# A change to a kernel

A Trainium2 kernel in raw Bass. Each change is traced through the code before it is run; then its result is given, and at the end why.

## The inputs

From the reference program:

~~~python
kernel_name = 'mk_gnn_preln_d4_gnn_r32_2cb539'
~~~

The reference program's inputs, by name, type and shape:

~~~text
x: float32 [3125, 128]
src: int32 [50000]
dst: int32 [50000]
edge_weight: float32 [50000]
L0_gnn_weight: float32 [128, 128]
L0_gnn_bias: float32 [128]
L1_gnn_Wl: float32 [128, 128]
L1_gnn_bl: float32 [128]
L1_gnn_Wr: float32 [128, 128]
L1_gnn_br: float32 [128]
L2_gnn_gat_W0: float32 [8, 128, 16]
L2_gnn_gat_a0_src: float32 [8, 16]
L2_gnn_gat_a0_dst: float32 [8, 16]
L2_gnn_gat_W1: float32 [8, 128, 128]
L2_gnn_gat_a1_src: float32 [8, 128]
L2_gnn_gat_a1_dst: float32 [8, 128]
L2_gnn_gcn_W0: float32 [128, 128]
L2_gnn_gcn_W1: float32 [128, 128]
L3_gnn_t: float32 [10, 128]
L3_gnn_init_weight: float32 [1, 128, 128]
L3_gnn_root_weight: float32 [1, 1, 128, 128]
L3_gnn_bias: float32 [1, 1, 1, 128]
~~~

## The kernel

This version passes the check below. Parts that the changes do not touch are left out, as marked.

~~~python
from contextlib import ExitStack
import concourse.bass as bass
from concourse import mybir
F32, BF16 = mybir.dt.float32, mybir.dt.bfloat16
F32R = mybir.dt.float32r
I32, U32, I16 = mybir.dt.int32, mybir.dt.uint32, mybir.dt.int16
ALU = mybir.AluOpType
ACT = mybir.ActivationFunctionType
AX_X = mybir.AxisListType.X
AX_XY = mybir.AxisListType.XY
P = 128
D = 128
N = 3125
NB = -(-N // P)
NP = NB * P
E = 50000
NC = 392
WIN = 16
H = 8
BC = 8
NBATCH = NC // BC
BIG = 1e30
STEPS = 10
GUARD = 5000
WORDS = 53200
CW = NB * NP // 2
# ... lines 27 to 32 left out
        self.sem, self.n = sem, 0
# ... lines 34 to 41 left out
        self.sem, self.base = sem, base
    def at(self, n):
        return self.base + n
class Signal:
    def __init__(self, sem):
        self.sem, self.end = sem, 0
# ... lines 48 to 56 left out
        self.c0 = c0
# ... lines 58 to 74 left out
    def __init__(self, at, word, end=WORDS):
        self.at, self.word, self.end = at, word, end
# ... lines 77 to 88 left out
def build(nc, a, out):
    ctx = ExitStack()
    with ctx:
        sem = lambda name: ctx.enter_context(nc.semaphore(name))
# ... lines 93 to 96 left out
        def at(word, shape, dt=F32, parts=P):
            n = 1
            for s in shape:
                n *= s
            w = n if dt in (F32, I32, U32) else -(-n // 2)
            assert word + w <= WORDS, (word, w)
            v = arena[0:parts, word:word + w]
            if dt != F32:
                v = v.bitcast(dt)
            if len(shape) == 2:
                v = v.rearrange("p (a b) -> p a b", b=shape[1])
            if len(shape) == 3:
                v = v.rearrange("p (a b c) -> p a b c", b=shape[1], c=shape[2])
            return v
# ... lines 111 to 128 left out
        ident = wide[:, P:2 * P]
# ... lines 130 to 232 left out
        def setup():
# ... lines 234 to 243 left out
            ends, ends_i, behind = s0.get([NB - 1]), s0.get([NB - 1], I32), s0.get([NB - 1])
# ... lines 245 to 406 left out
        l1_product, l1_evicted, l1_agg, l1_degrees = (sem(f"l1_{v}") for v in ("product", "evicted", "agg", "degrees"))
# ... lines 408 to 416 left out
        low_at = keep_end + NP
# ... lines 418 to 441 left out
        NODES = [Node(b) for b in range(NB)]
        FIRST_LATE = next(b for b in range(NB) if NODES[b].slot + 32 > NC)
        QUARTERS = [(b, q) for b in range(FIRST_LATE) for q in range(NLOW // QUAD)]
        def layer0_edges(early):
# ... lines 446 to 474 left out
            LAST = max(NC + 3, max(n.slot for n in NODES) + 17)
# ... lines 476 to 509 left out
            def dve(e):
# ... lines 511 to 528 left out
                def marks(g):
                    c0 = g * BC
# ... lines 531 to 534 left out
                def weigh(g):
                    c0 = g * BC
# ... lines 537 to 568 left out
                def high(n):
                    e.wait_ge(l1_h_made, n.b + 1)
                    ready[n.b] = do(e.tensor_copy(part_of(n.b, 0), Hh[n.k]))
# ... lines 572 to 579 left out
                def low(n):
                    e.wait_ge(own, ready[n.b])
                    e.tensor_tensor(part_of(n.b, 2), R1, part_of(n.b, 1), ALU.subtract).then_inc(l1_split, 1)
# ... lines 583 to 664 left out
            def act(e):
# ... lines 666 to 670 left out
                for c in range(LAST + 1):
# ... lines 672 to 679 left out
                    if 3 <= c < NC + 3:
# ... lines 681 to 689 left out
                        e.activation(first.of(ACC0, j), windows_in(j)[:, 0, 0:WIN], ACT.Copy).then_inc(l0_acc, 1)
# ... lines 691 to 694 left out
                    if c in take_at:
# ... lines 696 to 700 left out
                        e.activation(CT[i % 2], banks[:, 7, :].bitcast(BF16)[:, 0:QUAD * P], ACT.Copy, scale=LARGE, accum_out=indeg_in[:, q, b:b + 1]).then_inc(l1_evicted, 1)
# ... lines 702 to 765 left out
        def layer1_sums(begin, early):
            early.weights = node_weights.use(early.landed)
            AHEAD = 6
# ... lines 769 to 779 left out
            turned_in = lambda t: banks[:, (3, 7)[t % 2], :].bitcast(BF16)
# ... lines 781 to 800 left out
            def pe(e):
                def turn(t):
                    s0, b, q = late[t]
                    if t < 2:
                        e.wait_ge(l1_evicted, base)
                        e.wait_ge(early.added.sem, early.added.at(NB))
                    else:
                        e.wait_ge(l1_evicted, base + t - 1)
                    for s in range(q if s0 == ONE else QUAD):
                        block = C[:, ONE, (b + s) * P:(b + s + 1) * P] if s0 == ONE else C[:, s0 + q * QUAD + s, b * P:(b + 1) * P]
                        x = e.transpose(turned_in(t)[:, s * P:(s + 1) * P], block, identb)
                    x.then_inc(l1_turned, 1)
# ... lines 813 to 835 left out
            def act(e):
                begin(e)
                for t, (s0, b, q) in enumerate(late):
# ... lines 839 to 849 left out
                    if t == first_done:
                        for k in range(NLOW // QUAD):
                            e.wait_ge(l1_product, base + first_done - 2 + k)
                            e.activation(at(agg_at + k * QUAD * P, [QUAD * P]), banks[:, 4 + k, :], ACT.Copy).then_inc(l1_agg, 1)
                    if t == single_done:
                        e.wait_ge(l1_product, base + single_done)
                        e.activation(agg_of(ONE), banks[:, 4, 0:P], ACT.Copy).then_inc(l1_agg, 1)
                for k in range(NLOW // QUAD):
                    e.wait_ge(l1_product, base + len(late) - 2 + k)
                    e.activation(at(keep_end + k * QUAD * P, [QUAD * P]), banks[:, k, :], ACT.Copy).then_inc(l1_agg, 1)
# ... lines 860 to 880 left out
        def layer1_nodes(begin):
# ... lines 882 to 930 left out
            def act(e):
                begin(e)
                for g, (b0, n) in enumerate(groups()):
# ... lines 934 to 937 left out
                    e.activation(Ht[k][:, 0:n * P], banks[:, 6 + k, 0:n * P], ACT.Copy).then_inc(copied.sem, 1)
# ... lines 939 to 983 left out
        def layer1_tables(begin, early):
# ... lines 985 to 1067 left out
            def act(e):
                def copy_rows(g):
# ... lines 1070 to 1073 left out
                    e.activation(Ht[g % 2][:, 0:n * P], banks[:, 6, 0:n * P], ACT.Copy).then_inc(copied.sem, 1)
# ... lines 1075 to 1088 left out
                def tables(g):
# ... lines 1090 to 1093 left out
                    e.activation(H2t[g % 2][:, 0:n * P], banks[:, 7, 0:n * P], ACT.Copy).then_inc(n1_copied, 1)
                    for b in range(b0, b0 + n):
                        e.wait_ge(n1_table, b + 1)
                        e.activation(T0[:, b, :], banks[:, 4 + b % 2, 0:ROW], ACT.Copy).then_inc(n1_rows, 1)
# ... lines 1098 to 1191 left out
        def scores(i, turn, Hn, V, ES, space, begin):
# ... lines 1193 to 1198 left out
            def sp(e):
                begin(e)
                e.dma_start(Wg, gat[i]["W"].rearrange("h f k -> f h k")).then_inc(sc_w, 16)
                for j, k in enumerate(("src", "dst")):
                    if j:
                        e.wait_ge(sc_scaled, 2 * turn + 1)
                    e.dma_start(av.rearrange("p h k -> p (h k)"), gat[i][k].rearrange("h k -> (h k)").partition_broadcast(P)).then_inc(sc_a, 16)
            def pe(e):
                begin(e)
                e.wait_ge(sc_vec, turn + 1)
# ... lines 1209 to 1221 left out
            def act(e):
                for g, (b0, n) in enumerate(groups()):
# ... lines 1224 to 1227 left out
                    e.activation(Ht[k][:, 0:n * P], banks[:, 6 + k, 0:n * P], ACT.Copy).then_inc(copied.sem, 1)
            def dve(e):
                begin(e)
                e.wait_ge(sc_w, 16 * (turn + 1))
                for j in range(2):
                    e.wait_ge(sc_a, 32 * turn + 16 * (j + 1))
                    dve_own.settle(e)
                    e.tensor_tensor(pr, Wg, av, ALU.mult).then_inc(sc_scaled, 1)
                    e.wait_ge(sc_scaled, 2 * turn + j + 1)
# ... lines 1237 to 1246 left out
        def layer2_tables0(begin):
            H2 = at(keep_end, [NB, D])
            space = Space(at, keep_end + NP)
            V, ES = space.get([2 * H]), space.get([NB, 2 * H])
# ... lines 1251 to 1271 left out
        def layer2_edges(i, begin, nodes):
# ... lines 1273 to 1313 left out
            before = lambda ring, k: len(range(k, NBATCH, ring)) if i else 0
# ... lines 1315 to 1354 left out
            def dve(e):
# ... lines 1356 to 1359 left out
                def one_hot(b):
                    c0 = b * BC
                    if b >= RO:
                        e.wait_ge(e2_mm, nc0 + c0 + BC - RO * BC)
                    e.tensor_copy(OH[b % RO][:, :, WIN], SHARED[:, c0:c0 + BC])
                    e.tensor_tensor(OH[b % RO][:, :, 0:WIN], iota_w.unsqueeze(1).broadcast_to([P, BC, WIN]),
                                    REL[:, c0:c0 + BC].unsqueeze(2).broadcast_to([P, BC, WIN]), ALU.is_equal).then_inc(e2_onehot, 1)
                    e.wait_ge(e2_dst[b % 2], 16 * (before(2, b % 2) + b // 2 + 1))
# ... lines 1368 to 1412 left out
                def maxima(b):
                    k4, k3, k2 = b % R4, b % R3, b % 2
                    o = banks[0:64, 3, 0:2]
                    c0 = b * BC
                    if b >= R3:
                        e.wait_ge(e2_mm, nc0 + c0 + BC - R3 * BC)
# ... lines 1419 to 1493 left out
            def pe(e):
# ... lines 1495 to 1503 left out
                def turn(b):
                    e.wait_ge(e2_windows, nb0 + b + 1)
                    if b:
                        e.wait_ge(e2_ot, nb0 + b)
                        e.wait_ge(e2_sum, nb0 + b)
                    e.transpose(banks[:, 0, :].bitcast(BF16)[:, 0:P], OHW[b % 2], identb).then_inc(e2_turned, 1)
# ... lines 1510 to 1515 left out
                def turn_logits(b):
# ... lines 1517 to 1519 left out
                    e.transpose(banks[0:64, 2, 0:P], Z[b % 2], ident).then_inc(e2_zt, 1)
# ... lines 1521 to 1535 left out
                def turn_back(b):
# ... lines 1537 to 1539 left out
                    e.transpose(banks[:, 3, P:P + 64], DF[b % 2], ident[0:64, 0:64]).then_inc(e2_back, 1)
# ... lines 1541 to 1580 left out
            def act(e):
# ... lines 1582 to 1586 left out
                def windows_alone(b):
# ... lines 1588 to 1590 left out
                    e.activation(OHW[b % 2].rearrange("p (c w) -> p c w", w=WIN), OH[b % RO][:, :, 0:WIN], ACT.Copy).then_inc(e2_windows, 1)
                def turned(b):
# ... lines 1593 to 1595 left out
                    e.activation(OT[b % 2], banks[:, 0, :].bitcast(BF16)[:, 0:P], ACT.Copy).then_inc(e2_ot, 1)
                def logits_turned(b):
# ... lines 1598 to 1600 left out
                    e.activation(ZT[b % R3], banks[0:64, 2, 0:P], ACT.Copy).then_inc(e2_ztc, 1)
# ... lines 1602 to 1604 left out
                def turned_back(b):
# ... lines 1606 to 1608 left out
                    e.activation(A[b % R3][:, :, 0:H], banks[:, 3, P:P + 64].rearrange("p (c h) -> p c h", h=H), ACT.Copy).then_inc(e2_a, 1)
                def high_part(b):
# ... lines 1611 to 1615 left out
                    e.activation(AP[k3][:, :, 0, :], A[k3], ACT.Copy).then_inc(e2_hi, 1)
                def keep_shared(g):
# ... lines 1618 to 1622 left out
                    e.activation(SHW[g % 2], weights_in(c)[:, WIN:WIN + 1], ACT.Copy).then_inc(e2_kept, 1)
                def store(c):
# ... lines 1625 to 1632 left out
                    e.activation(first.of(acc, c), sums_in(c)[:, :, 0:WIN], ACT.Copy).then_inc(e2_acc, 1)
                    if c:
                        e.wait_ge(e2_sacc, nc0 + c)
                    e.activation(first.of(SACC, c), weights_in(c)[:, 0:WIN], ACT.Copy).then_inc(e2_sacc, 1)
# ... lines 1637 to 1680 left out
        def layer2_nodes0(begin, rows, turn=0):
            K = D // H
            space = Space(at, node_at)
            SV = space.get([NB, H + 1])
            Wg, Wc = space.get([H, K]), space.get([D])
            EX = space.get([NB, D])
            V = at(node_at, [2 * H])
            ES = at(node_at + 2 * H, [NB, 2 * H])
# ... lines 1689 to 1754 left out
        def layer2_mid(begin):
# ... lines 1756 to 1758 left out
            V, ES, SV = space.get([2 * H]), space.get([NB, 2 * H]), space.get([NB, H + 1])
# ... lines 1760 to 1784 left out
            def pe(e):
# ... lines 1786 to 1798 left out
                def turn(g):
                    b0, n = spans[g]
                    e.wait_ge(made.sem, made.at(g + 1))
                    if g >= 2:
                        e.wait_ge(copied.sem, copied.at(g - 1))
                    for q in range(n):
                        x = e.transpose(banks[:, 6 + g % 2, q * P:(q + 1) * P], X1[:, b0 + q, :], ident)
                    x.then_inc(turned.sem, 1)
# ... lines 1807 to 1824 left out
            def act(e):
# ... lines 1826 to 1836 left out
                def copy(g):
# ... lines 1838 to 1842 left out
                    e.activation(HT[k][:, 0:n * P], banks[:, 6 + k, 0:n * P], ACT.Copy).then_inc(copied.sem, 1)
# ... lines 1844 to 1849 left out
            def dve(e):
# ... lines 1851 to 1855 left out
                e.tensor_reduce(V, PR.rearrange("p a (h k) -> p (a h) k", k=D), AX_X, ALU.add).then_inc(sc_vec, 1)
# ... lines 1857 to 1862 left out
                def scale(g):
# ... lines 1864 to 1894 left out
        def layer2_nodes1(begin, rows):
            space = Space(at, node_at)
            SV = space.get([NB, H + 1])
# ... lines 1898 to 1950 left out
                layer_norm_dve(e, ln, X1, X2, Space(at, ln_at)).then_inc(made.sem, 1)
            return Stage(sp=sp, act=act, dve=dve, pe=pe, done=done)
        t_loaded, t_less, t_exp, t_norm, t_spread, t_made = (sem(f"t_{k}") for k in ("loaded", "less", "exp", "norm", "spread", "made"))
        d_scales = sem("d_scales")
        d_rows_in = [sem(f"d_rows_in{k}") for k in range(2)]
        d_rows_kept, d_diagonal, d_tx, d_mm, d_turned, d_summed = (sem(f"d_{k}") for k in ("rows_kept", "diagonal", "tx", "mm", "turned", "summed"))
# ... lines 1957 to 1966 stand in the diff
        tn_at = tb_at + STEPS * D
        TB = at(tb_at, [STEPS, D])
        tn, tm = at(tn_at, [STEPS]), at(tn_at + STEPS, [2])
        end_weights_at = tb_at - 100
        space3 = Space(at, end_weights_at, tb_at + (STEPS - 1) * D)
        end_Wg, end_Wc = space3.get([H, D]), space3.get([D])
        sdeg, dinv, dinvl, dinv2l = (space3.get([NB]) for _ in range(4))
# ... lines 1974 to 1977 left out
        T_even = rounded("counts_even", tiles_at, TILES * HALFW)
        U_parts = rounded("u_parts", U_at, UW)
        def weights_t(begin, bank, room, rows=tuple(range(STEPS))):
# ... lines 1981 to 1992 left out
            def dve(e):
# ... lines 1994 to 2006 left out
                e.tensor_copy(TB[:, rows[0]:, :].rearrange("p k f -> p (k f)"),
                              banks[:, bank:bank + 3, :].rearrange("p a f -> p (a f)")[:, 0:len(rows) * D]).then_inc(t_made, 1)
            return Stage(sp=sp, act=act, dve=dve, pe=pe)
        LAST, HALF = NB - 1, P // 2
# ... lines 2011 to 2015 left out
        def u_part(sb, j, rows=HALF):
            p, w = part_at(sb, j)
            return U_parts[p if sb < LAST else slice(p.start, p.start + rows), w:w + D]
        def u_high(sb, rows=HALF):
            return u_part(sb, 0, rows)
        def rows_of(v, sb, rows=HALF):
            return v if sb < LAST else v[0:rows]
# ... lines 2023 to 2025 left out
        class EndNodes:
            EARLY = NB - 2
# ... lines 2028 to 2063 left out
            def scaled_in(self, h, n, b):
                if b < self.EARLY:
                    return self.sums(h, n, b)
                low = 2 * D + (b - self.EARLY) * D
                return at(U_at, [H + 1, 4 * D])[:, h:h + n, low:low + D]
            def places(self, b, part):
                bank = {NB - 2: (2, 0, 3), NB - 1: (4, 5, 6)}.get(b, (2, 2, 2))[part]
# ... lines 2071 to 2098 left out
            def keep_weights(self, e, b):
                weight_sums, three = self.places(b, 0)
                e.wait_ge(self.product.sem, self.product.at(3 * b + 1))
                e.activation(self.SV[b % 2], weight_sums, ACT.Copy).then_inc(self.raw.sem, 1)
# ... lines 2103 to 2110 left out
            def weigh(self, e, b):
                SV = self.SV[b % 2]
# ... lines 2113 to 2116 left out
            def summed(self, e, b, step):
                do, settle = dve_own.do, lambda: dve_own.settle(e)
                g = self.span_of(b)
                x = self.XB[:, b - self.SPANS[g][0], :]
                heads = lambda h, n: self.scaled_in(h, n, b)
                one = lambda h: heads(h, 1)[:, 0, :]
                if step == 0:
                    self.evicted(e, b, 3)
                settle()
                if step < 2:
                    n = (4, 2)[step]
                    do(e.tensor_tensor(heads(0, n), heads(0, n), heads(n, n), ALU.add))
                if step == 2:
                    do(e.tensor_tensor(one(0), one(0), one(1), ALU.add))
                    settle()
                    do(e.tensor_tensor(one(0), one(0), one(H), ALU.max))
                if step == 3:
                    e.wait_ge(self.x_in.sem, self.x_in.at(16 * (g + 1)))
                    e.tensor_tensor(x, x, one(0), ALU.add).then_inc(self.added.sem, 1)
                    e.wait_ge(self.added.sem, self.added.at(b + 1))
                    do(e.bn_stats(self.stats[b % 2], x))
                if step == 4:
                    do(e.bn_aggr(self.mv[:, b, :], self.stats[b % 2]))
# ... lines 2140 to 2176 left out
            def begin_act(self, e):
                e.wait_ge(self.var.sem, self.var.at(1))
                e.activation(sdeg, dinv2l, ACT.Sqrt).then_inc(self.std.sem, 1)
            def begin_dve(self, e):
                e.tensor_scalar_add(dinv2l, indeg, 1.0).then_inc(self.var.sem, 1)
# ... lines 2182 to 2184 left out
            def degrees(self, e):
# ... lines 2186 to 2191 left out
                e.tensor_scalar_mul(dinv2l, dinv2l, LARGE).then_inc(d_scales, 1)
# ... lines 2193 to 2236 left out
        def layer2_end(ends):
            LATE = (NB - 2, NB - 1)
            G_LATE = ends.NS - 1
            def done(e):
                e.wait_ge(ends.stored.sem, ends.stored.at(16 * ends.NS))
            def sp(e):
                words = lambda b0, b1: slice(b0 * NP // 2, b1 * NP // 2)
                halves = lambda v: v[:, words(0, 18)].rearrange("p (h s w) -> p h s w", s=2, w=NP // 2)
                def returned(j, h0, h1, s):
                    e.dma_start(halves(counts)[:, h0:h1, s, :], halves(adj_rows)[:, h0:h1, s, :]).then_inc(ends.back[j].sem, 16)
                e.wait_ge(ends.made.sem, ends.made.at(G_LATE))
                returned(0, 0, 7, 0)
                e.wait_ge(e2_mm, 2 * NC)
                e.dma_start(counts[:, words(18, 24)], adj_rows[:, words(18, 24)]).then_inc(ends.back[1].sem, 16)
                e.wait_ge(ends.product.sem, ends.product.at(3 * NB))
                e.wait_ge(ends.added.sem, ends.added.at(LATE[0]))
# ... lines 2253 to 2255 left out
                for p in (0, HALF):
                    e.dma_start(counts[p:p + HALF, words(24, 25)], adj_rows[0:HALF, words(24, 25)]).then_inc(ends.back[3].sem, 16)
            def pe(e):
# ... lines 2259 to 2263 left out
                for b in LATE:
                    for k in range(3):
                        ends.products(e, b, k)
                ends.evicted(e, NB - 1, 3)
            def act(e):
                for b in LATE:
                    ends.keep_weights(e, b)
                    for k in range(3):
                        ends.scaled(e, b, k)
            def dve(e):
                for k in range(2, 5):
                    ends.summed(e, LATE[0] - 1, k)
                for b in LATE:
# ... lines 2277 to 2283 stand in the diff
            for s in range(STEPS - 1):
                order = SOURCES if s == 0 else tuple(range(NB))
                if s:
                    plan += [(s, sb, (r,)) for r in range(4) for sb in order[:LAG]]
                plan += [(s, sb, (0, 1, 2, 3)) for sb in order[LAG if s else 0:END]]
                plan += [(s, sb, (r,)) for r in range(4) for sb in order[END:]]
            return plan
        def diffusion(begin, ends):
            VISITS = visits()
            PIECE = [(s, sb, r) for s, sb, ranges in VISITS for r in ranges]
# ... lines 2294 to 2317 stand in the diff
            h_turned, h_copied = node_turned.use(len(PAIRS)), node_copied.use(len(PAIRS))
            product, scaled, made, stored = node_product.use(NGS), node_added.use(NGS), node_made.use(NGS), node_stored[1].use(16 * NGS + 16)
            space = Space(at, turned_at, U_at)
            TX = [space.get([D]) for _ in range(3)]
# ... lines 2322 to 2327 stand in the diff
            space = Space(at, tn_at + STEPS + 2)
            Wi, Bi = space.get([D]), space.get([D])
            DEAD = FULL * last + 4 * -(-NB // 2)
            def turned_sum(r):
                return W[r % 2]
            def tile(n):
                return T_even[:, n % TILES * HALFW:(n % TILES + 1) * HALFW]
            def piece_done(e, n):
                e.wait_ge(d_mm, n + 1)
            def even_columns(sb, r):
                d0, w = RANGES[r]
# ... lines 2339 to 2341 left out
            def even_counts(e, n):
                s, sb, r = PIECE[n]
                if n >= TILES:
                    piece_done(e, n - TILES)
                if s == 0:
                    ends.wait(e, sb)
                into = tile(n)[:, 0:RANGES[3][1]] if r == 3 else tile(n)
# ... lines 2349 to 2356 stand in the diff
                for j, (b, n) in enumerate(PAIRS):
                    if j:
                        e.wait_ge(d_rows_kept, 16 * j)
                    e.wait_ge(h_copied.sem, h_copied.at(j + 1))
                    e.dma_start(turned_rows[:, b * P:(b + n) * P], HS[j % 3][:, 0:n * P]).then_inc(d_rows_kept, 16)
                e.wait_ge(d_tx, NB)
                late = lambda v: v[:, words(14, 18)].rearrange("p (h s w) -> p h s w", s=2, w=NP // 2)[:, :, 0, :]
                e.dma_start(late(counts), late(adj_rows)).then_inc(ends.back[4].sem, 16)
                e.wait_ge(d_rows_kept, 16 * len(PAIRS))
                e.wait_ge(d_split, NB)
                for s in range(STEPS - 1):
                    for r, (d0, w) in enumerate(RANGES):
                        if s == last and r >= 2:
                            e.wait_ge(product.sem, product.at(2 * (r - 1)))
                        elif r >= 2:
                            e.wait_ge(d_turned, turns_made(s, r - 2))
                        elif s:
                            e.wait_ge(d_turned, turns_made(s - 1, r + 2))
                        e.dma_start(turned_sum(r)[:, 0:w], turned_rows[:, d0:d0 + w]).then_inc(d_rows_in[r % 2], 16)
# ... lines 2376 to 2383 left out
            def pool(e):
                def scaled_rows(n):
                    sb = SOURCES[n]
                    e.wait_ge(ends.made.sem, ends.made.at(ends.span_of(sb) + 1))
                    if n >= 3:
                        e.wait_ge(d_split, n - 2)
                    e.tensor_tensor(TX[n % 3], ends.home(sb), TB[:, STEPS - 1, :], ALU.mult).then_inc(d_tx, 1)
                def diagonal(b):
                    if b >= 4:
                        e.wait_ge(h_turned.sem, h_turned.at((b - 4) // 2 + 1))
                    e.tensor_scalar(DG[b % 4], ident, sdeg[:, b:b + 1], None, ALU.mult).then_inc(d_diagonal, 1)
                e.wait_ge(t_made, 1)
                e.wait_ge(d_scales, 2)
                e.wait_ge(ends.product.sem, ends.product.at(3 * NB - 2))
                for n in range(9):
                    scaled_rows(n)
                for b0, n in PAIRS:
# ... lines 2401 to 2404 left out
            def pe(e):
                def matmuls(v):
                    s, sb, ranges = VISITS[v]
                    order = order_of(s)
                    e.wait_ge(d_hi, NB * s + order.index(sb) + 1)
                    e.wait_ge(d_split, NB * s + order.index(sb) + 1)
                    if s == 0:
                        ends.wait(e, sb)
                    parts = 1 if sb == LAST else 2
                    for j in range(parts):
                        weight = U_parts[:, sb * 2 * D + j * D:sb * 2 * D + (j + 1) * D]
                        start, stop = sb == order[0] and j == 0, sb == order[-1] and j == parts - 1
                        for i, r in enumerate(ranges):
                            n = FIRST[v] + i
# ... lines 2419 to 2426 stand in the diff
                            if j == 0:
                                e.wait_ge(d_even_act if by_act(n) else d_even_dve, evens[n])
                            if r < 3:
                                x = e.matmul(banks[:, 2 * r + 1, 0:HALFW], weight, tile(n), start=start, stop=stop)
                            else:
                                x = e.matmul(banks[:, 6, 0:w], weight, tile(n)[:, 0:w], start=start, stop=stop)
                            if j == parts - 1:
                                x.then_inc(d_mm, 1)
                def turn_h(j):
                    b0, n = PAIRS[j]
                    e.wait_ge(d_diagonal, b0 + n)
                    if j:
                        e.wait_ge(h_copied.sem, h_copied.at(j))
# ... lines 2440 to 2458 stand in the diff
                    e.wait_ge(o_weight, 1)
                    for q in range(n):
                        b = b0 + q
                        c0 = b * P - RANGES[r][0]
                        rows = P if b < LAST else N - LAST * P
                        x = e.matmul(banks[0:rows, bank, q * D:(q + 1) * D], turned_sum(r)[:, c0:c0 + rows], Wi, start=True, stop=True)
                    x.then_inc(product.sem, 1)
                for v, (s, sb, ranges) in enumerate(VISITS):
                    matmuls(v)
# ... lines 2468 to 2475 stand in the diff
            def act(e):
                def high_first(n):
                    sb = SOURCES[n]
                    if sb == 1:
# ... lines 2480 to 2492 stand in the diff
                    if j >= 3:
                        e.wait_ge(d_rows_kept, 16 * (j - 2))
                    e.activation(HS[j % 3][:, 0:n * P], banks[:, 7, 0:n * P], ACT.Copy).then_inc(h_copied.sem, 1)
                def scaled_product(g):
                    r, b0, n, bank = GROUPS[g]
# ... lines 2498 to 2500 left out
                    for q in range(n):
                        b = b0 + q
                        rows = P if b < LAST else N - LAST * P
                        x = e.activation(XO[g % 2][0:rows, q, :], banks[0:rows, bank, q * D:(q + 1) * D], ACT.Copy, scale=dinv[0:rows, b:b + 1])
                    x.then_inc(scaled.sem, 1)
                def store(g):
                    r, b0, n, bank = GROUPS[g]
# ... lines 2508 to 2510 left out
                    else:
                        e.dma_start(blocks(out[b0 * P:LAST * P, :]), XR[:, b0:LAST, :]).then_inc(stored.sem, 16)
                        e.dma_start(out[LAST * P:N, :], XR[0:N - LAST * P, LAST, :]).then_inc(stored.sem, 16)
                for n in range(-8, COUNT):
                    m = n + AHEAD
                    if 0 <= m < COUNT and paired[m] and PIECE[m][2] == 0:
                        s, sb, r = PIECE[m]
                        if m + 1 >= TILES:
                            piece_done(e, m + 1 - TILES)
                        if s == 0:
                            ends.wait(e, sb)
                        k = m % TILES * HALFW
                        both = C_even[:, sb, 0:4 * HALFW].rearrange("p (i two) -> p i two", two=2)[:, :, 0]
                        e.activation(T_even[:, k:k + 2 * HALFW], both, ACT.Copy).then_inc(d_even_act, 2)
                    elif 0 <= m < COUNT and by_act(m) and not paired[m]:
                        into, counts = even_counts(e, m)
                        e.activation(into, counts, ACT.Copy).then_inc(d_even_act, 1)
                    ends.late_act(e, n)
                    if n % 2 == 0 and (n + 8) // 2 < NB:
# ... lines 2530 to 2537 stand in the diff
                            store(group_at[n] - 2)
                scaled_product(NGS - 1)
                for g in range(NGS - 3, NGS):
                    store(g)
            def dve(e):
                do, settle = dve_own.do, lambda: dve_own.settle(e)
                def low_first(n):
                    sb = SOURCES[n]
# ... lines 2546 to 2559 stand in the diff
                    d0, w = RANGES[r]
                    rows = turned_sum(r)
                    piece_done(e, FULL * s + range_end[r] - 1)
                    e.wait_ge(d_rows_in[r % 2], 16 * (2 * s + r // 2 + 1))
                    if r == 3:
                        e.scalar_tensor_tensor(rows[:, 0:w], rows[:, 0:w], tn[:, k:k + 1], banks[:, 6, 0:w], ALU.mult, ALU.add).then_inc(d_summed, 1)
                    else:
                        two = rows.rearrange("p (i two) -> p i two", two=2)
                        e.scalar_tensor_tensor(two[:, :, 1], two[:, :, 1], tn[:, k:k + 1], banks[:, 2 * r, 0:HALFW], ALU.mult, ALU.add)
                        e.scalar_tensor_tensor(two[:, :, 0], two[:, :, 0], tn[:, k:k + 1], banks[:, 2 * r + 1, 0:HALFW], ALU.mult, ALU.add).then_inc(d_summed, 1)
                def rows_out(g):
                    r, b0, n, bank = GROUPS[g]
# ... lines 2572 to 2575 left out
                    do(e.tensor_tensor(xo[:, 0:whole, :], xo[:, 0:whole, :], Bi.unsqueeze(1).broadcast_to([P, whole, D]), ALU.add))
                    if whole < n:
                        do(e.tensor_tensor(xo[0:N - LAST * P, whole, :], xo[0:N - LAST * P, whole, :], Bi[0:N - LAST * P], ALU.add))
                    settle()
                    if whole < n:
                        do(e.scalar_tensor_tensor(xr[0:N - LAST * P, whole, :], xo[0:N - LAST * P, whole, :], 0.0, xr[0:N - LAST * P, whole, :], ALU.max, ALU.add))
                        settle()
                    e.scalar_tensor_tensor(xr[:, 0:whole, :], xo[:, 0:whole, :], 0.0, xr[:, 0:whole, :], ALU.max, ALU.add).then_inc(made.sem, 1)
                e.wait_ge(t_norm, 1)
                for n in range(-8, COUNT):
                    ends.late_dve(e, n)
                    if n == 0:
                        ends.evicted(e, NB - 1, 3)
                        do(e.memset(U_parts[:, LAST * 2 * D:LAST * 2 * D + D].bitcast(F32), 0.0))
                        settle()
                    if 0 <= n + AHEAD < COUNT and not by_act(n + AHEAD):
                        into, counts = even_counts(e, n + AHEAD)
# ... lines 2593 to 2603 stand in the diff
                        rows_out(group_at[n] - 1)
                rows_out(NGS - 2)
                rows_out(NGS - 1)
            return Stage(sp=sp, act=act, pool=pool, dve=dve, pe=pe)
        def output(begin):
            space = Space(at, tables_at + NB * 3 * D)
# ... lines 2610 to 2616 left out
            def sp(e):
# ... lines 2618 to 2621 left out
                for g, (b0, n) in enumerate(groups()):
# ... lines 2623 to 2644 left out
            def act(e):
                begin(e)
                for g, (b0, n) in enumerate(groups()):
# ... lines 2648 to 2651 left out
                    e.activation(YT[k][:, 0:n * P], banks[:, k, 0:n * P], ACT.Copy).then_inc(copied.sem, 1)
# ... lines 2653 to 2675 left out
        low = Space(at, ring_at + 2 * NP, CW)
# ... lines 2677 to 2693 left out
        def my(e, turn, value=16):
            e.wait_ge(turn, value)
            e.sem_clear(turn)
# ... lines 2697 to 2738 left out
        def pass_pe(e, kind, i):
            table, cols, key, other = pass_of(kind, i)
            with e.Fori(0, NC):
                my(e, turn_pe)
                e.matmul(banks[:, 0, 0:P], KF.broadcast_to([P, P]), ident, start=True, stop=True).then_inc(turn_dve, 16)
                if kind == MAXIMA:
                    for h in range(cols):
                        my(e, turn_pe)
                        e.matmul(banks[:, 1, 0:P], VA[:, h:h + 1].broadcast_to([P, P]), ident, start=True, stop=True).then_inc(turn_dve, 16)
# ... lines 2748 to 2834 left out
        def any_sums(layer, begin):
# ... lines 2836 to 2853 left out
            def pe(e):
                pass_pe(e, kind, 0)
                for b in range(NB):
                    my(e, turn_pe)
                    e.transpose(banks[:, 0, 0:P], LB0[:, 0:D], ident).then_inc(turn_dve, 16)
# ... lines 2859 to 2879 left out
        def any_attention(i, begin):
# ... lines 2881 to 2893 left out
            def pe(e):
                pass_pe(e, MAXIMA, i)
                pass_pe(e, ATTENTION, i)
                for b in range(NB):
                    for h in range(H + 1):
                        my(e, turn_pe)
                        e.transpose(banks[:, 0, 0:P], LB2[:, h * D:(h + 1) * D], ident).then_inc(turn_dve, 16)
                    my(e, turn_pe)
                    e.transpose(banks[0:H + 1, 0, 0:P], LB2[:, (H + 1) * D:COLS], ident).then_inc(turn_dve, 16)
# ... lines 2903 to 2918 left out
        def any_diffusion(begin):
# ... lines 2920 to 2940 left out
            def dve(e):
# ... lines 2942 to 2951 left out
                e.tensor_tensor(Y, HX, weight(STEPS - 1), ALU.mult).then_inc(turn_dve, 16)
# ... lines 2953 to 2988 left out
        def regular_stages():
# ... lines 2990 to 2994 left out
            ends = EndNodes()
# ... lines 2996 to 3090 left out
~~~

## The check

Each version is built for the chip and then run in the instruction-level simulator with its race detector on. The run must end, and the outputs must be finite and agree with the reference within bounds. A version can fail by a data race, a semaphore race, a deadlock, NaN or inf, wrong values, a read of memory that it has not written, or a refusal by the build. The simulator fills memory that was never written with NaN and refuses most reads of bytes that still belong to an earlier tile.

## Change 1, to the kernel above

~~~diff
--- before.py
+++ after.py
@@ -1957,10 +1957,10 @@
         d_hi, d_split, d_even_act, d_even_dve = (sem(f"d_{k}") for k in ("hi", "split", "even_act", "even_dve"))
         HALFW = 448
         RANGES = [(0, 2 * HALFW), (2 * HALFW, 2 * HALFW), (4 * HALFW, 2 * HALFW), (6 * HALFW, HALFW)]
-        TILES = 8
+        TILES = 6
         tiles_at = -(-(tables_at + 32) // P) * P - 32
         turned_at = tiles_at + TILES * HALFW
-        U_at = turned_at + 2 * 2 * HALFW
+        U_at = turned_at + 3 * 2 * HALFW
         UW = (NB - 1) * 2 * D + D
         scales_at = U_at + UW
         tb_at = tables_at + 2 * NB * 3 * D // 2 + 2 * NB + 10 * D
@@ -2277,7 +2277,7 @@
                     ends.weigh(e, b)
             return Stage(sp=sp, act=act, dve=dve, pe=pe, done=done)
         o_weight = sem("o_weight")
-        LAG = 6
+        LAG = 7
         END = NB - LAG
         def visits():
             plan = []
@@ -2294,24 +2294,29 @@
             FULL = 4 * NB
             FIRST = [sum(len(v[2]) for v in VISITS[:i]) for i in range(len(VISITS))]
             COUNT = len(PIECE)
-            AHEAD = 5
+            AHEAD = 4
             assert COUNT == FULL * (STEPS - 1)
             paired = [len(ranges) == 4 for s, sb, ranges in VISITS for r in ranges]
-            by_act = lambda n: PIECE[n][2] < 2 if paired[n] else n % 2 == 0
+            by_act = lambda n: PIECE[n][2] < 2 if paired[n] else n % 3 > 0
             evens = [sum(by_act(m) == by_act(n) for m in range(n + 1)) for n in range(COUNT)]
             range_end = [FULL - LAG * (3 - r) for r in range(4)]
             order_of = lambda s: SOURCES if s == 0 else tuple(range(NB))
             PAIRS = [(b, min(2, NB - b)) for b in range(0, NB, 2)]
             pair_at = {4 * (j + 4) + 3: j for j in range(len(PAIRS))}
-            TURNS = [(0, 0, 4, 0), (0, 4, 3, 1), (1, 7, 4, 2), (1, 11, 3, 3), (2, 14, 4, 4), (2, 18, 3, 7), (3, 21, 4, 6)]
-            NT = len(TURNS)
-            places = [range_end[0] + 1, range_end[0] + 3, range_end[1] + 1, range_end[1] + 3, FULL + 1, FULL + 3, FULL + 5]
-            turn_at = {FULL * s + place: (s, t) for s in range(STEPS - 2) for t, place in enumerate(places)}
-            turns_of = [2, 4, 6, 7]
-            freed = {0: 7, 1: 7, 2: 14, 3: 14, 4: 18, 6: NB}
+            RANGE_BLOCKS = [(0, 7), (7, 7), (14, 7), (21, 4)]
+            QUADS = [(i, j) for j in range(4) for i in range(4)]
+            NQ = len(QUADS)
+            first_end = range_end[0] - 1
+            at_places = lambda rows: {FULL * s + first_end + p: (s, *v) for s in range(STEPS - 2) for p, v in rows}
+            sum_at = at_places([(3, (0,)), (13, (1,)), (27, (2,)), (33, (3,))])
+            sum_at.update({FULL * (STEPS - 2) + range_end[r] - 1: (STEPS - 2, r) for r in range(4)})
+            turn_at = at_places([(p + k, (r, 2 * k)) for r, p in enumerate((5, 19, 34, 48)) for k in range(NQ // 2)])
+            high_at = at_places([(13, (0, 0, 4)), (16, (0, 4, 3)), (27, (1, 7, 4)), (30, (1, 11, 3)), (42, (2, 14, 4)), (45, (2, 18, 3)), (56, (3, 21, 4))])
+            low_at = at_places([(p + k, (b0 + 2 * k, min(2, n - 2 * k))) for p, (b0, n) in zip((15, 29, 44, 58), RANGE_BLOCKS) for k in range(-(-n // 2))])
+            places = [range_end[0] + 1, range_end[0] + 3, range_end[1] + 1, range_end[1] + 3]
             last = STEPS - 2
             GROUPS = [(0, 0, 4, 7), (0, 4, 3, 0), (1, 7, 4, 1), (1, 11, 3, 2), (2, 14, 4, 3), (2, 18, 3, 4), (3, 21, 4, 5)]
-            group_at = {FULL * last + place: g for g, place in enumerate((*places[0:4], range_end[2] + 2, range_end[2] + 4))}
+            group_at = {FULL * last + place: g for g, place in enumerate((*places, range_end[2] + 2, range_end[2] + 4))}
             NGS = len(GROUPS)
             weights = node_weights.use(48)
             rows_in = node_x.use(16)
@@ -2322,6 +2327,7 @@
             DG = [space.get([P]) for _ in range(4)]
             HS = [space.get([2 * P]) for _ in range(3)]
             W = [at(turned_at + k * 2 * HALFW, [2 * HALFW]) for k in range(2)]
+            V = at(turned_at + 2 * 2 * HALFW, [2 * HALFW // P, P])
             space = Space(at, U_at, U_at + END * 2 * D)
             XR = space.get([NB, D])
             XO = [space.get([4, D]) for _ in range(2)]
@@ -2349,8 +2355,10 @@
                 return into, even_columns(sb, r)
             def turned_in(bank, q, n=P):
                 return banks[0:n, bank, q * P:(q + 1) * P]
+            def turned_row(b, rows):
+                return V[0:rows, b - RANGE_BLOCKS[min(b // 7, 3)][0], :]
             def turns_made(s, r):
-                return NT * s + turns_of[r]
+                return NQ * (4 * s + r + 1)
             def sp(e):
                 begin(e)
                 words = lambda b0, b1: slice(b0 * NP // 2, b1 * NP // 2)
@@ -2419,8 +2427,6 @@
                             d0, w = RANGES[r]
                             if start and s:
                                 e.wait_ge(d_summed, 4 * (s - 1) + r + 1)
-                                if 2 * r in freed:
-                                    e.wait_ge(d_split, NB * s + freed[2 * r])
                             if r < 3:
                                 w0 = sb * NP // 2 + d0 // 2
                                 e.matmul(banks[:, 2 * r, 0:HALFW], weight, C_odd[:, w0:w0 + HALFW], start=start, stop=stop)
@@ -2440,19 +2446,6 @@
                     for q in range(n):
                         x = e.matmul(turned_in(7, q), ends.home(b0 + q), DG[(b0 + q) % 4], start=True, stop=True)
                     x.then_inc(h_turned.sem, 1)
-                def turn(s, t):
-                    r, b0, n, bank = TURNS[t]
-                    e.wait_ge(d_summed, 4 * s + r + 1)
-                    if bank == 7 and s == 0:
-                        e.wait_ge(h_copied.sem, h_copied.at(len(PAIRS)))
-                    elif bank == 7:
-                        e.wait_ge(d_split, NB * s + b0 + n)
-                    for q in range(n):
-                        b = b0 + q
-                        c0 = b * P - RANGES[r][0]
-                        rows = P if b < LAST else HALF
-                        x = e.transpose(turned_in(bank, q, rows), turned_sum(r)[:, c0:c0 + rows], ident)
-                    x.then_inc(d_turned, 1)
                 def products(g):
                     r, b0, n, bank = GROUPS[g]
                     e.wait_ge(d_summed, 4 * last + r + 1)
@@ -2468,8 +2461,6 @@
                     n = FIRST[v] + len(ranges) - 1
                     if n in pair_at:
                         turn_h(pair_at[n])
-                    if n in turn_at:
-                        turn(*turn_at[n])
                     if n in group_at:
                         products(group_at[n])
                 products(NGS - 1)
@@ -2480,13 +2471,11 @@
                         e.wait_ge(ends.added.sem, ends.added.at(NB))
                     e.wait_ge(d_tx, n + 1)
                     e.activation(u_part(sb, 0), rows_of(TX[n % 3], sb), ACT.Copy, scale=rows_of(dinvl, sb)[:, sb:sb + 1]).then_inc(d_hi, 1)
-                def high(s, t):
-                    r, b0, n, bank = TURNS[t]
-                    e.wait_ge(d_turned, NT * s + t + 1)
-                    for q in range(n):
-                        b = b0 + q
+                def high(s, r, b0, n):
+                    e.wait_ge(d_turned, turns_made(s, r))
+                    for b in range(b0, b0 + n):
                         rows = P if b < LAST else HALF
-                        e.activation(u_part(b, 0, rows), turned_in(bank, q, rows), ACT.Copy, scale=rows_of(dinv2l, b, rows)[:, b:b + 1]).then_inc(d_hi, 1)
+                        e.activation(u_part(b, 0, rows), turned_row(b, rows), ACT.Copy, scale=rows_of(dinv2l, b, rows)[:, b:b + 1]).then_inc(d_hi, 1)
                 def kept(j):
                     b0, n = PAIRS[j]
                     e.wait_ge(h_turned.sem, h_turned.at(j + 1))
@@ -2530,8 +2519,8 @@
                         high_first((n + 8) // 2)
                     if n in pair_at:
                         kept(pair_at[n])
-                    if n in turn_at:
-                        high(*turn_at[n])
+                    if n in high_at:
+                        high(*high_at[n])
                     if n in group_at:
                         scaled_product(group_at[n])
                         if group_at[n] >= 2:
@@ -2546,14 +2535,25 @@
                     e.wait_ge(d_hi, n + 1)
                     e.scalar_tensor_tensor(u_part(sb, 1), rows_of(TX[n % 3], sb), rows_of(dinvl, sb)[:, sb:sb + 1], u_high(sb),
                                            ALU.mult, ALU.subtract).then_inc(d_split, 1)
-                def low(s, t):
-                    r, b0, n, bank = TURNS[t]
-                    e.wait_ge(d_turned, NT * s + t + 1)
-                    e.wait_ge(d_hi, NB * (s + 1) + b0 + n)
-                    for q in range(n):
-                        b = b0 + q
+                def turn(s, r, q):
+                    b0, n = RANGE_BLOCKS[r]
+                    e.wait_ge(d_summed, 4 * s + r + 1)
+                    if r:
+                        before = NB * (s + 1) + b0
+                    else:
+                        before = NB * (s + 1)
+                    e.wait_ge(d_hi, before)
+                    e.wait_ge(d_split, before)
+                    for i, j in QUADS[q:q + 2]:
+                        blocks_in = n if r < 3 or j < 2 else n - 1
+                        rows = turned_sum(r).rearrange("p (b d) -> p b d", d=P)
+                        e.transpose(V[32 * j:32 * j + 32, 0:blocks_in, 32 * i:32 * i + 32],
+                                    rows[32 * i:32 * i + 32, 0:blocks_in, 32 * j:32 * j + 32]).then_inc(d_turned, 1)
+                def low(s, b0, n):
+                    for b in range(b0, b0 + n):
                         rows = P if b < LAST else HALF
-                        e.scalar_tensor_tensor(u_part(b, 1, rows), turned_in(bank, q, rows), rows_of(dinv2l, b, rows)[:, b:b + 1], u_high(b, rows),
+                        e.wait_ge(d_hi, NB * (s + 1) + b + 1)
+                        e.scalar_tensor_tensor(u_part(b, 1, rows), turned_row(b, rows), rows_of(dinv2l, b, rows)[:, b:b + 1], u_high(b, rows),
                                                ALU.mult, ALU.subtract).then_inc(d_split, 1)
                 def summed(s, r):
                     k = STEPS - 2 - s
@@ -2593,11 +2593,13 @@
                         e.tensor_copy(into, counts).then_inc(d_even_dve, 1)
                     if n % 2 == 0 and (n + 8) // 2 < NB:
                         low_first((n + 8) // 2)
+                    if n in sum_at:
+                        summed(*sum_at[n])
                     if n in turn_at:
-                        low(*turn_at[n])
-                    if n >= 0 and n % FULL + 1 in range_end:
-                        summed(n // FULL, range_end.index(n % FULL + 1))
-                    if n == FULL * 2:
+                        turn(*turn_at[n])
+                    if n in low_at:
+                        low(*low_at[n])
+                    if n == FULL * 3:
                         e.wait_ge(weights.sem, weights.at(48))
                         e.tensor_tensor(Wi, Wi, Wr, ALU.add).then_inc(o_weight, 1)
                     if n in group_at and group_at[n]:
~~~

### Trace

1. The diff by hunk.
- Constants: `TILES` 8 to 6, and `U_at` gains a third 896-word block.
- `LAG` 6 to 7, so `END` = 18.
- `AHEAD` 5 to 4, a new `by_act`, and tables `sum_at`, `turn_at`, `high_at`, `low_at` in place of `TURNS`, `freed` and PE's `turn`.
- New SBUF tile `V` [7, 128].
- `turns_made` counts 16 per range.
- PE drops its transposes into PSUM and its `freed` wait.
- ACT `high` reads `V`. DVE gains a 32x32 `turn`, and its `low` reads `V`.
- `summed` is placed by `sum_at`, and the `Wi` add moves to `FULL * 3`.

2. Space. Old `U_at` = tiles_at + 8*448 + 1792 = tiles_at + 5376. New: 6*448 + 2688 = 5376, so everything from `U_at` up is unmoved. TX, DG and HS take 384 + 512 + 768 = 1664 words, below W's 1792. `V` takes words 1792 to 2687, so it overlays neither W nor TX, DG and HS. `XR` and `XO` need 3200 + 1024 = 4224 words against 18*256 = 4608.

3. `DEAD` = 800 + 52. In the last step 28 single pieces come first, then sb 7 to 12 take 24, so sb 0 to 12 are finished at 852. XR covers sb 0 to 12.5 and XO lies behind; the old LAG gave 24 + 28 = 52 too, so the constant agrees.

4. Can a paired tile write run past tile 5? At s=0 paired visits start at 0, 4, ..., 68; later at 100s+28, and so on. Every such m is a multiple of 4, so m % 6 is 0, 2 or 4, and `T_even[:, k:k + 2 * HALFW]` stays within 6 tiles. It waits `piece_done(e, m + 1 - TILES)`, which covers tiles m and m+1.

5. Can six tiles deadlock? A visit's first `d_mm` needs all four of its tiles. At base+2 DVE waits for piece base-4, whose visit needs tiles up to base-1; those were made at iterations up to base-5, before it. At base ACT waits for piece base-5. In the single runs m waits for m-6, all of whose tiles are earlier in both streams. No cycle appears. `evens` is counted with the same `by_act` that PE uses.

6. Schedule, with `range_end` = 79, 86, 93, 100 and `first_end` = 78. Relative to 100s: sums at 81, 91, 105, 111; turns at 83-90, 97-104, 112-119, 126-133; highs at 91/94, 105/108, 120/123, 134; lows at 93-96, 107-110, 122-125, 136-137. PE starts next-step ranges at 100, 107, 114 and 121 and waits `d_summed`, supplied at 81, 91, 105 and 111 in time. The first sb 7 piece is 128 and its low is at 107. sb 21 is at 172, after 136. In the last step `sum_at` gives 78, 85, 92, 99, as the old rule would with the new `range_end`.

7. Does ACT's high block DVE's turn or the reverse? High (2) at 120 waits for turns through DVE 119; DVE 119 fills m=123, waits for piece 117, whose tiles ACT made by 113. DVE 126 waits for `d_hi` from ACT 123, which needs piece 121 (m=127); that start needs the sum at DVE 111. Both chains run backwards in time.

8. SP. Range 2's load into W[0] waits `turns_made(s, 0)`, reached at DVE 90 and needed at 105. Range 3 waits for DVE 104 and is needed at 111. Next step's r=0 waits `turns_made(s, 2)`, at 119. Each range makes 16 increments, matching `NQ * (4 * s + r + 1)`. Turns exist for s = 0 to 7; the last step's SP waits need no turns beyond s=7, and for ranges 2 and 3 they use `product`.

9. Transpose semantics. `V[32j, b, 32i]` receives `rows[32i, b, 32j]`, so V[d, b, p] = W[p, 128b+d], which is the full transpose. For r=3 only 448 columns are live: block 24 has 64, so j<2 takes 4 blocks and j>=2 takes 3. `turned_row(24, 64)` reads V[0:64, 3], all written. The Trainium skill's VectorE page allows SBUF transposes in 32x32 blocks only, which is what each call asks for; the operands are [32, n, 32] on both sides with one input.

10. Are V's hazards closed? Before overwriting, `turn` waits for `d_hi` and `d_split` at NB*(s+1)+b0, meaning both readers of the previous range finished. ACT reads after `d_turned`. DVE `low` waits for `d_hi` of its block, which follows ACT's wait on all 16 transposes, so the same-engine read after write has a semaphore behind it. The turn's own read of W follows `d_summed`. `low` now has two SBUF inputs, V and `u_high`; V starts at partition 0, and `part_at` is left out.

11. Is U overwritten while PE still reads it? For s>=1 the tail is sb 18 to 24, and blocks 0 to 17 are finished in all ranges by piece 71. Range 2's high at 120 follows ACT's tile at iteration 119 (m=123 is not ACT's, so 118, m=122, waits for piece 116), past piece 99. At s=0 the tail is SOURCES[18:], whose order is left out. Range 1's high at 105 comes after m=109, which is ACT's (109 % 3 = 1) and waits for piece 103, so any tail block 7 to 13 is safe. Only a tail block in 0 to 6 would be exposed, since high at 91 follows only piece 89.

12. Evidence on that tail: `late` returns sb 14 and 16 after `d_tx` NB, and sb 1 carries the wait on the late nodes, whose scratch covers the odd blocks, so the odd ones appear to follow in order. The old highs for blocks 0 to 13 also ran before piece 99, so the old six-block tail lay in 14 to 24. The block added by LAG 7 is left open. It is not printed.

13. Removed waits. The `freed` wait and the bank 7 wait on `d_split` protected turned blocks in PSUM, which no longer exist there; the bank 7 wait on `h_copied` kept the removed transposes off the results of `turn_h`. `turn_h` keeps its own `h_copied` wait. PE start keeps `d_summed`, which follows DVE's reads of both banks of the range.

14. TX and DG now lie where tiles 6 and 7 were, and pool writes them after `ends.product.at(3 * NB - 2)`. The placement of any earlier tenant of those words is left out; nothing printed shows a late reader. W is loaded only after `d_rows_kept` reaches its end and `d_split` reaches NB, so TX, DG and HS are dead by then.

15. The `Wi` add at 300 comes long before products in step 8, which wait `o_weight`.

16. Weighing: every printed hazard closes. The riskiest new access is V's reuse across ranges, closed by `e.wait_ge(d_hi, before)` and `e.wait_ge(d_split, before)`. The left-out SOURCES order and the former tenants under TX and DG remain as the possible race. The forecast is a pass.

Verdict before the run: it passes the check (chance of passing: 75 in 100).

### Result

The version passed the check. It also gave the right result on a Trainium2 chip.

## Why change 1 passed

A near version read memory that it had not written, or went out of bounds:

~~~text
RuntimeError: Attempt to read data for sbuf tensor u_parts_51 (id: 9) accessed memory that's potentially conflicting with
  - arena (line 94, 
~~~

From that version to this one:

~~~diff
--- before.py
+++ after.py
@@ -1958,8 +1958,8 @@
         HALFW = 448
         RANGES = [(0, 2 * HALFW), (2 * HALFW, 2 * HALFW), (4 * HALFW, 2 * HALFW), (6 * HALFW, HALFW)]
-        TILES = 8
+        TILES = 6
         tiles_at = -(-(tables_at + 32) // P) * P - 32
         turned_at = tiles_at + TILES * HALFW
-        U_at = turned_at + 2 * 2 * HALFW
+        U_at = turned_at + 3 * 2 * HALFW
         UW = (NB - 1) * 2 * D + D
         scales_at = U_at + UW
@@ -2295,5 +2295,5 @@
             FIRST = [sum(len(v[2]) for v in VISITS[:i]) for i in range(len(VISITS))]
             COUNT = len(PIECE)
-            AHEAD = 5
+            AHEAD = 4
             assert COUNT == FULL * (STEPS - 1)
             paired = [len(ranges) == 4 for s, sb, ranges in VISITS for r in ranges]
@@ -2328,5 +2328,5 @@
             HS = [space.get([2 * P]) for _ in range(3)]
             W = [at(turned_at + k * 2 * HALFW, [2 * HALFW]) for k in range(2)]
-            V = at(end_weights_at, [2 * HALFW // P, P])
+            V = at(turned_at + 2 * 2 * HALFW, [2 * HALFW // P, P])
             space = Space(at, U_at, U_at + END * 2 * D)
             XR = space.get([NB, D])
@@ -2583,5 +2583,4 @@
                     e.scalar_tensor_tensor(xr[:, 0:whole, :], xo[:, 0:whole, :], 0.0, xr[:, 0:whole, :], ALU.max, ALU.add).then_inc(made.sem, 1)
                 e.wait_ge(t_norm, 1)
-                e.wait_ge(ends.product.sem, ends.product.at(3 * NB - 2))
                 for n in range(-8, COUNT):
                     ends.late_dve(e, n)
@@ -2601,5 +2600,5 @@
                     if n in low_at:
                         low(*low_at[n])
-                    if n == FULL * 2:
+                    if n == FULL * 3:
                         e.wait_ge(weights.sem, weights.at(48))
                         e.tensor_tensor(Wi, Wi, Wr, ALU.add).then_inc(o_weight, 1)
~~~

The easiest place to break was the address of the new tile `V`, 896 words that every `turn` writes while PE is still working through U. In this version `V = at(turned_at + 2 * 2 * HALFW, ...)` starts 1792 words after `turned_at`, and `U_at = turned_at + 3 * 2 * HALFW` starts at 2688. `V` therefore ends exactly where U begins. `TILES = 6` pays for the room: 6*448 + 2688 = 5376, the same as 8*448 + 1792, so U itself did not move.

The near version had `V = at(end_weights_at, ...)`. That is `tables_at` + 10930 - 100 = `tables_at` + 10830, so `V` runs to 11725. By its rounding formula `tiles_at` lies 0 to 127 words above `tables_at`. U then starts at most at `tables_at` + 5503 and ends no earlier than 11648, so at least 818 words of `V` lay inside U, from about block 20 or 21 upward.

The message names a read of `u_parts_51` conflicting with `arena`, which is the tensor that `at` slices. It is cut off there, so the pair is likely PE's U weights against the `V` transposes. The deciding rule comes from the task's check and the message: the simulator refuses most reads of bytes that belong to another tile.

The trace in hindsight. The forecast was right. Step 2 decided it: it puts `V` at words 1792 to 2687 and keeps `U_at` at 5376. It did not name U as the neighbour at risk, and step 16 ranked reuse of `V` above its placement.

Step 6 is false in "sb 21 is at 172": sb 18 opens the tail at 172, so sb 21 is first read at 175, still after its low at 136. Step 7 is false in "whose tiles ACT made by 113": 117 % 3 = 0, so DVE made tile 117 at iteration 113, and ACT's tile 116 came at 112.

Steps 11 and 12 rested on a guess about `SOURCES`, and step 14 on the earlier tenants' left-out placement. The pass shows no fault there in the simulator.

To carry over. When a change adds a scratch tile at a hand-computed arena address, put its first and last word beside every other named region that is live at the same time, separately allocated tensors such as `U_parts` included, before studying the waits.
